# Limiting the number of row gathers in flight in the gpsimd sum pass

A Trainium2 kernel in raw Bass, reviewed for correctness before it was run.

## The reference

~~~python
import numpy as np
import jax
import jax.numpy as jnp
def _softmax(x, axis=-1):
    return jax.nn.softmax(x, axis=axis)
def _gelu(x):
    return jax.nn.gelu(x, approximate=True)
def _silu(x):
    return jax.nn.silu(x)
def _sigmoid(x):
    return jax.nn.sigmoid(x)
def _layernorm(x, axis=-1, eps=1e-05):
    m = jnp.mean(x, axis=axis, keepdims=True)
    v = jnp.var(x, axis=axis, keepdims=True)
    return (x - m) / jnp.sqrt(v + eps)
def _scatter_add(tgt, idx, src, axis=0):
    return tgt.at[idx].add(src)
def _segment_sum(src, seg, n):
    return jax.ops.segment_sum(src, seg, n)
kernel_name = 'mk_gnn_preln_d4_gnn_r8_c6f7a5'
def setup_inputs(seed: int=0):
    np.random.seed(seed)
    _w = jnp.asarray
    def _rec_inputs():
        import jax
        import jax.numpy as jnp
        _gk = jax.random.key(seed)
        x = -0.0001006 + 1 * jax.random.normal(jax.random.fold_in(_gk, 1), (6250, 96), jnp.float32)
        src = jax.random.randint(jax.random.fold_in(_gk, 2), (200000,), 0, 6250, jnp.int32)
        dst = jax.random.randint(jax.random.fold_in(_gk, 3), (200000,), 0, 6250, jnp.int32)
        _o = jnp.argsort(dst, stable=True)
        src = src[_o]
        dst = dst[_o]
        edge_attr_32 = 0.000196303 + 1.00016 * jax.random.normal(jax.random.fold_in(_gk, 12), (200000, 32), jnp.float32)
        return (x, src, dst, edge_attr_32)
    x, src, dst, edge_attr_32 = _rec_inputs()
    def _L0_gnn_setup():
        import jax, jax.numpy as jnp
        import numpy as np
        N_NODES = 6250
        N_EDGES = 100000
        D = 96
        N_LAYERS = 3
        key = jax.random.key(seed)
        ks = jax.random.split(key, 8)
        s = 1.0 / np.sqrt(D)
        x = jax.random.normal(ks[0], (N_NODES, D), dtype=jnp.float32)
        edge_index = jax.random.randint(ks[1], (2, N_EDGES), 0, N_NODES, dtype=jnp.int32)
        W_in = jax.random.normal(ks[2], (D, D), dtype=jnp.float32) * s
        b_in = jnp.zeros((D,), dtype=jnp.float32)
        gcn_W = jax.random.normal(ks[3], (N_LAYERS, D, D), dtype=jnp.float32) * s
        gcn_b = jnp.zeros((N_LAYERS, D), dtype=jnp.float32)
        W_out = jax.random.normal(ks[4], (D, D), dtype=jnp.float32) * s
        b_out = jnp.zeros((D,), dtype=jnp.float32)
        return {'x': x, 'edge_index': edge_index, 'W_in': W_in, 'b_in': b_in, 'gcn_W': gcn_W, 'gcn_b': gcn_b, 'W_out': W_out, 'b_out': b_out}
    _L0_gnn_all = _L0_gnn_setup()
    _L0_gnn_in = {k: v for k, v in _L0_gnn_all.items() if k in ('W_in', 'b_in', 'gcn_W', 'gcn_b', 'W_out', 'b_out')}
    del _L0_gnn_all
    def _L1_gnn_setup():
        import jax, jax.numpy as jnp
        import numpy as np
        N = 6250
        E = 100000
        D = 96
        def _gcn_conv(x, W, b, src, dst, norm, n):
            h = x @ W
            msg = h[src] * norm[:, None]
            out = jax.ops.segment_sum(msg, dst, num_segments=n)
            return out + b
        key = jax.random.key(seed)
        ks = jax.random.split(key, 6)
        scale = 1.0 / np.sqrt(D)
        return {'x': jax.random.normal(ks[0], (N, D), jnp.float32), 'edge_index': jax.random.randint(ks[1], (2, E), 0, N, dtype=jnp.int64), 'W1': jax.random.normal(ks[2], (D, D), jnp.float32) * scale, 'b1': jnp.zeros((D,), jnp.float32), 'a1': jnp.full((1,), 0.25, jnp.float32), 'W2': jax.random.normal(ks[3], (D, D), jnp.float32) * scale, 'b2': jnp.zeros((D,), jnp.float32)}
    _L1_gnn_all = _L1_gnn_setup()
    _L1_gnn_in = {k: v for k, v in _L1_gnn_all.items() if k in ('W1', 'b1', 'a1', 'W2', 'b2')}
    del _L1_gnn_all
    def _L2_gnn_setup():
        import jax, jax.numpy as jnp
        import numpy as np
        N, E = (6250, 100000)
        ND, ED = (96, 32)
        def _gelu(x):
            return jax.nn.gelu(x, approximate=False)
        key = jax.random.key(seed)
        ks = jax.random.split(key, 16)
        s = lambda fan_in: 1.0 / np.sqrt(fan_in)
        inp = {'x': jax.random.normal(ks[0], (N, ND), jnp.float32), 'edge_index': jax.random.randint(ks[1], (2, E), 0, N, jnp.int32), 'edge_attr': jax.random.normal(ks[2], (E, ED), jnp.float32), 'mW1': jax.random.uniform(ks[3], (ND + ED, ND), jnp.float32, -s(ND + ED), s(ND + ED)), 'mb1': jnp.zeros((ND,), jnp.float32), 'mW2': jax.random.uniform(ks[4], (ND, ND), jnp.float32, -s(ND), s(ND)), 'mb2': jnp.zeros((ND,), jnp.float32), 'gW1': jax.random.uniform(ks[5], (ND + ED, ND), jnp.float32, -s(ND + ED), s(ND + ED)), 'gb1': jnp.zeros((ND,), jnp.float32), 'gW2': jax.random.uniform(ks[6], (ND, 1), jnp.float32, -s(ND), s(ND)), 'gb2': jnp.zeros((1,), jnp.float32), 'uW1': jax.random.uniform(ks[7], (2 * ND, ND), jnp.float32, -s(2 * ND), s(2 * ND)), 'ub1': jnp.zeros((ND,), jnp.float32), 'uW2': jax.random.uniform(ks[8], (ND, ND), jnp.float32, -s(ND), s(ND)), 'ub2': jnp.zeros((ND,), jnp.float32), 'ln_g': jnp.ones((ND,), jnp.float32), 'ln_b': jnp.zeros((ND,), jnp.float32)}
        return inp
    _L2_gnn_all = _L2_gnn_setup()
    _L2_gnn_in = {k: v for k, v in _L2_gnn_all.items() if k in ('mW1', 'mb1', 'mW2', 'mb2', 'gW1', 'gb1', 'gW2', 'gb2', 'uW1', 'ub1', 'uW2', 'ub2', 'ln_g', 'ln_b')}
    del _L2_gnn_all
    def _L3_gnn_setup():
        import jax, jax.numpy as jnp
        import numpy as np
        N_NODES = 6250
        N_EDGES = 100000
        D_MODEL = 96
        HEADS = 4
        key = jax.random.key(seed)
        ks = jax.random.split(key, 6)
        scale = 1.0 / np.sqrt(D_MODEL)
        return {'embeds': jax.random.normal(ks[0], (N_NODES, D_MODEL), dtype=jnp.float32), 'qW': jax.random.normal(ks[1], (D_MODEL, D_MODEL), dtype=jnp.float32) * scale, 'kW': jax.random.normal(ks[2], (D_MODEL, D_MODEL), dtype=jnp.float32) * scale, 'vW': jax.random.normal(ks[3], (D_MODEL, D_MODEL), dtype=jnp.float32) * scale, 'rows': jax.random.randint(ks[4], (N_EDGES,), 0, N_NODES, dtype=jnp.int32), 'cols': jax.random.randint(ks[5], (N_EDGES,), 0, N_NODES, dtype=jnp.int32)}
    _L3_gnn_all = _L3_gnn_setup()
    _L3_gnn_in = {k: v for k, v in _L3_gnn_all.items() if k in ('qW', 'kW', 'vW')}
    del _L3_gnn_all
    return {'x': x, 'src': src, 'dst': dst, 'edge_attr_32': edge_attr_32, 'L0_gnn_W_in': _L0_gnn_in['W_in'], 'L0_gnn_b_in': _L0_gnn_in['b_in'], 'L0_gnn_gcn_W': _L0_gnn_in['gcn_W'], 'L0_gnn_gcn_b': _L0_gnn_in['gcn_b'], 'L0_gnn_W_out': _L0_gnn_in['W_out'], 'L0_gnn_b_out': _L0_gnn_in['b_out'], 'L1_gnn_W1': _L1_gnn_in['W1'], 'L1_gnn_b1': _L1_gnn_in['b1'], 'L1_gnn_a1': _L1_gnn_in['a1'], 'L1_gnn_W2': _L1_gnn_in['W2'], 'L1_gnn_b2': _L1_gnn_in['b2'], 'L2_gnn_mW1': _L2_gnn_in['mW1'], 'L2_gnn_mb1': _L2_gnn_in['mb1'], 'L2_gnn_mW2': _L2_gnn_in['mW2'], 'L2_gnn_mb2': _L2_gnn_in['mb2'], 'L2_gnn_gW1': _L2_gnn_in['gW1'], 'L2_gnn_gb1': _L2_gnn_in['gb1'], 'L2_gnn_gW2': _L2_gnn_in['gW2'], 'L2_gnn_gb2': _L2_gnn_in['gb2'], 'L2_gnn_uW1': _L2_gnn_in['uW1'], 'L2_gnn_ub1': _L2_gnn_in['ub1'], 'L2_gnn_uW2': _L2_gnn_in['uW2'], 'L2_gnn_ub2': _L2_gnn_in['ub2'], 'L2_gnn_ln_g': _L2_gnn_in['ln_g'], 'L2_gnn_ln_b': _L2_gnn_in['ln_b'], 'L3_gnn_qW': _L3_gnn_in['qW'], 'L3_gnn_kW': _L3_gnn_in['kW'], 'L3_gnn_vW': _L3_gnn_in['vW']}
def reference(x, src, dst, edge_attr_32, L0_gnn_W_in, L0_gnn_b_in, L0_gnn_gcn_W, L0_gnn_gcn_b, L0_gnn_W_out, L0_gnn_b_out, L1_gnn_W1, L1_gnn_b1, L1_gnn_a1, L1_gnn_W2, L1_gnn_b2, L2_gnn_mW1, L2_gnn_mb1, L2_gnn_mW2, L2_gnn_mb2, L2_gnn_gW1, L2_gnn_gb1, L2_gnn_gW2, L2_gnn_gb2, L2_gnn_uW1, L2_gnn_ub1, L2_gnn_uW2, L2_gnn_ub2, L2_gnn_ln_g, L2_gnn_ln_b, L3_gnn_qW, L3_gnn_kW, L3_gnn_vW):
    import jax
    import jax.numpy as jnp
    def _L0_gnn_ref(x, edge_index, W_in, b_in, gcn_W, gcn_b, W_out, b_out):
        import jax, jax.numpy as jnp
        import numpy as np
        N_NODES = 6250
        N_EDGES = 100000
        D = 96
        N_LAYERS = 3
        N = x.shape[0]
        loop = jnp.arange(N, dtype=edge_index.dtype)
        row = jnp.concatenate([edge_index[0], loop])
        col = jnp.concatenate([edge_index[1], loop])
        deg = jax.ops.segment_sum(jnp.ones_like(col, dtype=x.dtype), col, num_segments=N)
        dinv = jnp.where(deg > 0, jax.lax.rsqrt(deg), 0.0)
        norm = (dinv[row] * dinv[col])[:, None]
        def gcn_conv(h, W, b):
            hw = h @ W.T
            msg = norm * hw[row]
            out = jax.ops.segment_sum(msg, col, num_segments=N)
            return out + b
        h = jax.nn.relu(x @ W_in.T + b_in)
        for l in range(N_LAYERS):
            h = h + jax.nn.relu(gcn_conv(h, gcn_W[l], gcn_b[l]))
        return h @ W_out.T + b_out
    def _L1_gnn_ref(x, edge_index, W1, b1, a1, W2, b2):
        import jax, jax.numpy as jnp
        import numpy as np
        N = 6250
        E = 100000
        D = 96
        def _gcn_conv(x, W, b, src, dst, norm, n):
            h = x @ W
            msg = h[src] * norm[:, None]
            out = jax.ops.segment_sum(msg, dst, num_segments=n)
            return out + b
        n = x.shape[0]
        loop = jnp.arange(n, dtype=edge_index.dtype)
        src = jnp.concatenate([edge_index[0], loop])
        dst = jnp.concatenate([edge_index[1], loop])
        ones = jnp.ones(src.shape[0], dtype=x.dtype)
        deg = jax.ops.segment_sum(ones, dst, num_segments=n)
        dinv = jnp.where(deg > 0, jax.lax.rsqrt(deg), 0.0)
        norm = dinv[src] * dinv[dst]
        h = _gcn_conv(x, W1, b1, src, dst, norm, n)
        h = jnp.where(h > 0, h, a1 * h)
        h = _gcn_conv(h, W2, b2, src, dst, norm, n)
        return h
    def _L2_gnn_ref(x, edge_index, edge_attr, mW1, mb1, mW2, mb2, gW1, gb1, gW2, gb2, uW1, ub1, uW2, ub2, ln_g, ln_b):
        import jax, jax.numpy as jnp
        import numpy as np
        N, E = (6250, 100000)
        ND, ED = (96, 32)
        def _gelu(x):
            return jax.nn.gelu(x, approximate=False)
        src, dst = (edge_index[0], edge_index[1])
        edge_input = jnp.concatenate([x[src], edge_attr], axis=-1)
        messages = _gelu(edge_input @ mW1 + mb1) @ mW2 + mb2
        gates = jax.nn.sigmoid(_gelu(edge_input @ gW1 + gb1) @ gW2 + gb2)
        aggregated = jax.ops.segment_sum(messages * gates, dst, num_segments=x.shape[0])
        combined = jnp.concatenate([x, aggregated], axis=-1)
        update = _gelu(combined @ uW1 + ub1) @ uW2 + ub2
        h = x + update
        mu = jnp.mean(h, axis=-1, keepdims=True)
        var = jnp.mean(jnp.square(h - mu), axis=-1, keepdims=True)
        return (h - mu) * jax.lax.rsqrt(var + 1e-05) * ln_g + ln_b
    def _L3_gnn_ref(embeds, qW, kW, vW, rows, cols):
        import jax, jax.numpy as jnp
        import numpy as np
        N_NODES = 6250
        N_EDGES = 100000
        D_MODEL = 96
        HEADS = 4
        nvar, d = embeds.shape
        dh = d // HEADS
        e = rows.shape[0]
        q = (embeds[rows] @ qW).reshape(e, HEADS, dh)
        k = (embeds[cols] @ kW).reshape(e, HEADS, dh)
        v = (embeds[cols] @ vW).reshape(e, HEADS, dh)
        scores = jnp.clip(jnp.einsum('ehd,ehd->eh', q, k), -10.0, 10.0)
        exp_s = jnp.exp(scores)
        norms = jax.ops.segment_sum(exp_s, rows, num_segments=nvar)[rows]
        w = exp_s / (norms + 1e-08)
        res = jax.ops.segment_sum(w[:, :, None] * v, rows, num_segments=nvar).reshape(nvar, d)
        return embeds + res
    edge_index = jnp.stack([src, dst])
    h = jnp.maximum(_layernorm(x, axis=-1), 0.0)
    x = x + _L0_gnn_ref(h, edge_index, L0_gnn_W_in, L0_gnn_b_in, L0_gnn_gcn_W, L0_gnn_gcn_b, L0_gnn_W_out, L0_gnn_b_out)
    h = jnp.maximum(_layernorm(x, axis=-1), 0.0)
    x = x + _L1_gnn_ref(h, edge_index, L1_gnn_W1, L1_gnn_b1, L1_gnn_a1, L1_gnn_W2, L1_gnn_b2)
    h = jnp.maximum(_layernorm(x, axis=-1), 0.0)
    x = x + _L2_gnn_ref(h, edge_index, edge_attr_32, L2_gnn_mW1, L2_gnn_mb1, L2_gnn_mW2, L2_gnn_mb2, L2_gnn_gW1, L2_gnn_gb1, L2_gnn_gW2, L2_gnn_gb2, L2_gnn_uW1, L2_gnn_ub1, L2_gnn_uW2, L2_gnn_ub2, L2_gnn_ln_g, L2_gnn_ln_b)
    h = jnp.maximum(_layernorm(x, axis=-1), 0.0)
    x = x + _L3_gnn_ref(h, L3_gnn_qW, L3_gnn_kW, L3_gnn_vW, src, dst)
    return x
_drawn_inputs = setup_inputs
def setup_inputs(seed=0):
    import zlib
    import numpy as np
    out = dict(_drawn_inputs(seed))
    spreads = {'L0_gnn_b_in': (0.0, 0.1),
     'L0_gnn_gcn_b': (0.0, 0.1),
     'L0_gnn_b_out': (0.0, 0.1),
     'L1_gnn_b1': (0.0, 0.1),
     'L1_gnn_b2': (0.0, 0.1),
     'L2_gnn_mb1': (0.0, 0.1),
     'L2_gnn_mb2': (0.0, 0.1),
     'L2_gnn_gb1': (0.0, 2.0),
     'L2_gnn_ub1': (0.0, 0.429),
     'L2_gnn_ub2': (0.0, 0.1),
     'L2_gnn_ln_g': (1.0, 0.2),
     'L2_gnn_ln_b': (0.0, 0.1)}
    factors = {'L2_gnn_gW1': 8.0, 'L2_gnn_gW2': 8.0}
    for name, (base, spread) in spreads.items():
        noise = np.random.default_rng([zlib.crc32(name.encode()), seed]).standard_normal(out[name].shape)
        drawn = base * np.exp(spread * noise) if base else spread * noise
        out[name] = jnp.asarray(drawn.astype(out[name].dtype))
    for name, factor in factors.items():
        out[name] = (out[name] * factor).astype(out[name].dtype)
    return out
~~~

## The kernel before

This version passed the check below.

Parts that the change does not touch are left out, as marked.

~~~python
from contextlib import ExitStack
import numpy as np
import concourse.bass as bass
from concourse import mybir
F32 = mybir.dt.float32
BF16 = mybir.dt.bfloat16
F16 = mybir.dt.float16
I32 = mybir.dt.int32
ALU = mybir.AluOpType
ACT = mybir.ActivationFunctionType
AX_X = mybir.AxisListType.X
N = 6250
EDGES = 200000
D = 96
ED = 32
HEADS = 4
DH = D // HEADS
P = 128
TILES = -(-N // P)
NPAD = TILES * P
FULL = N // P
REST = N - FULL * P
GRP = 4
GROUPS = -(-TILES // GRP)
CH = P
U = 14
ITER = -(-EDGES // (CH * 2 * U))
STEPS = ITER * 2 * U
E = CH * STEPS
BATCHES = 2 * ITER
PADS = E - EDGES
assert PADS % (NPAD - N) == 0
EG = 4
UG = -(-U // EG)
PIECES = 4
BANKS = 7
assert U == 2 * BANKS
ROOM = 16
SLOTS_E = 2
PACK = 5
PACKS = -(-2 * U // PACK)
ADDS = PACKS
MW = D + 1
AW = D + HEADS
ACCS = 3
TRASH = P
AROWS = 50 * P
assert AROWS >= NPAD + TRASH
LAGS = 64
LISTS_FROM = 4
DHI = 20
GD = 8
WIN = 3 * P
SETS = 7
GRPS = TILES * P // GD
QG = GRPS // SETS
PER = P // GD
ROW = 392
KEYS = GD * TILES
SUB = 2
SUBS = GD // SUB
HOMES = 4
MARK = 4
assert PER // MARK == HOMES
START = 2
RUNS = PER * SUBS
KSTEP = SUB + 1
assert SUB * LAGS <= P
DEPTH = 4
assert QG * SETS == GRPS and QG <= P and E % ROW == 0
PARTS = 2
TOP_BITS = 14
ONE_BIT = float(1 << 23)
BOUNDED = ("W_in_T", "gcn_T0", "gcn_T1", "gcn_T2", "W_out_T", "L1_gnn_W1", "L1_gnn_W2")
HEADS_TOP, HEADS_UNIT = 4.0, 64.0
assert D * HEADS_TOP * HEADS_UNIT < 32768.0
HALF = (TILES + 1) // 2
DEEP = 6
assert TILES % DEEP == 1 and DEEP % 2 == 0
GW = 3 * D
BIASES = ["L0_gnn_b_in", "L0_gnn_b_out", "L1_gnn_b1", "L1_gnn_b2", "L2_gnn_mb1", "L2_gnn_gb1", "L2_gnn_mb2",
          "L2_gnn_ub1", "L2_gnn_ub2", "L2_gnn_ln_g", "L2_gnn_ln_b"]
WEIGHTS = ["W_in_T", "gcn_T0", "gcn_T1", "gcn_T2", "W_out_T", "L1_gnn_W1", "L1_gnn_W2", "mW1_x", "gW1_x",
           "L2_gnn_mW2", "uW1_x", "uW1_a", "L2_gnn_uW2", "L3_gnn_qW", "L3_gnn_kW", "L3_gnn_vW"]
C_ID, C_TRI, C_IOTA = 0, P, 2 * P
C_BEFORE = C_IOTA + GRP * P
C_TRASH = C_BEFORE + P
C_GRP = C_TRASH + 1
C_BOUND = C_GRP + GROUPS
C_OPEN = C_BOUND + SETS
C_SPARE = C_OPEN + 1
C_W = C_SPARE + 1
ZERO_ROW = E + 1
CONVS = 5
GATE, ATTEND = CONVS, CONVS + 1
AHEAD = 3
FAST_STAGES = 4 + 4 * GROUPS + 1
HW = 32
SB = GRP * P
LAG = 3
SLOTS = 4
MT = 7
CHUNKS = TILES // MT
RING = 3
assert CHUNKS * MT == TILES
STEPS_A = [(b, (d,)) for b in range(GROUPS - 1) for d in range(TILES)]
STEPS_A += [(GROUPS - 1, tuple(range(MT * c + lo, MT * c + hi))) for c in range(CHUNKS) for lo, hi in ((0, GRP), (GRP, MT))]
FIRST_A = [b * TILES for b in range(GROUPS)] + [len(STEPS_A)]
assert MT - GRP <= GRP and (NPAD - (GROUPS - 1) * SB) * GRP <= SB
HIGH, LOW = float(np.exp(np.float32(10.0))), float(np.exp(np.float32(-10.0)))
def shape_constants():
    c = np.zeros((P, C_W), np.float32)
    c[:, C_ID:C_ID + P] = np.eye(P)
    c[:, C_TRI:C_TRI + P] = np.triu(np.ones((P, P)))
    c[:, C_IOTA:C_IOTA + GRP * P] = np.arange(GRP * P)
    c[:, C_BEFORE:C_BEFORE + P] = np.tril(np.ones((P, P)), -1)
    c[:, C_TRASH] = NPAD + np.arange(P)
    c[:, C_GRP:C_GRP + GROUPS] = np.arange(GROUPS) * GRP * P
    c[:, C_BOUND:C_BOUND + SETS] = GD * (np.arange(SETS) * QG + np.arange(P)[:, None])
    c[:, C_SPARE] = E + 2 * np.arange(P)
    c[:, C_OPEN] = STEPS * (np.arange(P) + 1) - 1 - c[:, C_SPARE]
    return c
def build(nc, x, src, dst, row_heads, src_rows, dst_rows, edge_t, consts, weights, bias, gcn_b, scalars, gate_w, mg_edge, qk_w, out):
    def dram(name, shape, dt=F32):
        return nc.dram_tensor(name, shape, dt, kind="Internal").ap()
    table = dram("table", (NPAD, D))
    table_mg = dram("table_mg", (NPAD, 2 * D))
    table_q = dram("table_q", (NPAD, D))
    table_kv = dram("table_kv", (NPAD, 2 * D))
    run_m = dram("run_m", (E + 2 * P, AW))
    node_deg = dram("node_deg", (NPAD,))
    node_ends = dram("node_ends", (NPAD,), I32)
    adj = dram("adj", (TILES << DHI, 1), F16)
    adj_v = adj.rearrange("(d p s n) o -> d p (s n o)", d=TILES, p=P, n=P)
    acc_d = [dram(f"acc{a}", (AROWS, AW)) for a in range(ACCS)]
    def by_chunk(ap):
        return ap.rearrange("(p s) f -> p s f", p=CH)
    def by_tile(ap):
        return ap.rearrange("(t p) f -> p t f", p=P)
    with ExitStack() as ctx:
        def sb(name, shape, dt=F32):
            return ctx.enter_context(nc.sbuf_tensor(name, shape, dt))
        def ps(name, shape, dt=F32):
            return ctx.enter_context(nc.psum_tensor(name, shape, dt))
        def sem(name):
            return ctx.enter_context(nc.semaphore(name))
        X = sb("X", [P, TILES, D])
        H = sb("H", [P, TILES, D])
        T = sb("T", [P, TILES, D])
        VA = sb("VA", [P, TILES * (D + AW)])
        V = VA[:, 0:TILES * D].rearrange("p (t f) -> p t f", t=TILES)
        AGG = VA[:, TILES * D:].rearrange("p (t f) -> p t f", t=TILES)
        KV = VA[:, 0:TILES * 2 * D].rearrange("p (t f) -> p t f", t=TILES)
        GA = sb("GA", [P, 2 * ROOM * (GW + 2 * D)])
        G = GA[:, 0:2 * U * GW].rearrange("p (h u f) -> p h u f", h=2, u=U)
        A = GA[:, 2 * U * GW:2 * U * (GW + 2 * D)].rearrange("p (h u f) -> p h u f", h=2, u=U)
        R = sb("R", [CH, 2, U, AW])
        Mr = sb("M", [CH, ROOM, AW])
        M = Mr[:, 0:U, :]
        EA = sb("EA", [P, 2, UG, CH])
        keep = sb("keep", [CH, STEPS])
        si = [sb(f"si{h}", [CH, U], I32) for h in (0, 1)]
        di = [sb(f"di{h}", [CH, U], I32) for h in (0, 1)]
        ai = [sb(f"ai{h}", [CH, U], I32) for h in (0, 1)]
        flags = sb("flags", [CH, 4])
        tops = sb("tops", [P, TILES])
        scales = sb("scales", [P, CONVS, 2])
        dinv_s = sb("dinv_s", [P, TILES])
        limits = sb("limits", [P, 12])
        bounds_w = sb("bounds_w", [1, len(BOUNDED) + 1])
        flag = sb("flag", [P, 1], I32)
        small = sb("small", [CH, 4, U * HEADS])
        C = sb("C", [P, C_W])
        W_all = sb("W", [P, len(WEIGHTS), D])
        W = W_all[0:D, :, :]
        W_sums = W_all[0:MW, WEIGHTS.index("L2_gnn_mW2"), :]
        B = sb("B", [P, len(BIASES) + 3, D])
        gw2 = sb("gw2", [P, D])
        sc = sb("sc", [P, 2])
        BD = sb("BD", [P, EG, 2, D])
        hT_sums = sb("hT", [P, 2, GRP * P])
        hT = hT_sums[0:D, :, :]
        b_in = sb("b_in", [D, 1])
        deg = sb("deg", [P, TILES])
        dinv = sb("dinv", [P, TILES])
        has_in = sb("has_in", [P, TILES])
        ends = sb("ends", [P, TILES], I32)
        st = sb("st", [P, 5, TILES])
        lastg = sb("lastg", [CH, GROUPS])
        open_c = sb("open_c", [CH, 1])
        open_at = sb("open_at", [CH, 1], I32)
        scratch = AGG[:, :, :].rearrange("p t f -> p (t f)")
        sources = scratch[:, 0:STEPS].bitcast(I32)
        dst_hi = scratch[0:CH, STEPS:2 * STEPS]
        dst_lo = scratch[0:CH, 2 * STEPS:3 * STEPS]
        g_flat = G[:, :, :, :].rearrange("p h u f -> p (h u f)")
        a_flat = GA[:, 2 * U * GW:]
        lo_bits = [a_flat[0:CH, h * U * P // 2:(h + 1) * U * P // 2].bitcast(BF16).rearrange("p (u f) -> p u f", u=U)
                   for h in (0, 1)]
        hi_bits = [g_flat[0:CH, h * 1024:h * 1024 + U * 64 // 2].bitcast(BF16).rearrange("p (u f) -> p u f", u=U)
                   for h in (0, 1)]
        h_flat = H[:, :, :].rearrange("p t f -> p (t f)")
        v_flat = V[:, :, :].rearrange("p t f -> p (t f)")
        wide = STEPS + 2 * LAGS
        key_d = a_flat[0:CH, SETS * WIN:SETS * WIN + wide].bitcast(I32)
        hT_all = g_flat[0:D, 2 * U * GW - NPAD:]
        zeros = a_flat[:, SETS * WIN + wide:SETS * WIN + wide + AROWS // P * AW // 2]
        below_h = a_flat[0:QG, 0:SETS * WIN // 2].bitcast(mybir.dt.float16).rearrange("p (s f) -> p s f", s=SETS)
        below_2 = a_flat[0:QG, SETS * WIN // 2:SETS * WIN * 3 // 4].bitcast(mybir.dt.float16).rearrange("p (s f) -> p s f", s=SETS)
        below_4 = a_flat[0:QG, SETS * WIN * 3 // 4:SETS * WIN * 7 // 8].bitcast(mybir.dt.float16).rearrange("p (s f) -> p s f", s=SETS)
        place_h = a_flat[0:QG, SETS * WIN + wide:SETS * WIN * 3 // 2 + wide].bitcast(mybir.dt.float16).rearrange("p (s f) -> p s f", s=SETS)
        real_d = key_d[:, LAGS:LAGS + STEPS]
        r_flat = R[:, :, :, :].rearrange("p h u f -> p (h u f)")
        va = VA[:, :]
        t_flat = T[:, :, :].rearrange("p t f -> p (t f)")
        ea_flat = EA[:, :, :, :].rearrange("p h g e -> p (h g e)")
        spread = ea_flat[:, 0:6 * TILES].rearrange("p (t k) -> p t k", k=6)
        s_flat = small[:, :, :].rearrange("p k u -> p (k u)")
        def sets(ap, at, n):
# ... lines 220 to 368 left out
        sources_landed = sem("sources_landed")
        rows_landed = [sem(f"rows_landed{h}") for h in (0, 1)]
        rows_added = sem("rows_added")
        sums_ready = [sem(f"sums_ready{h}") for h in (0, 1)]
# ... lines 373 to 529 left out
            def load_edges(h, i):
                if not first(i):
                    sp.wait_ge(edge_added, i * (2 * UG) + UG * (h - 1))
                passed(sp, sp_passed)
                sp.dma_start(EA[:, h, :, :], edge_t[:, bass.ds(i * (2 * UG) + UG * h, UG), :]
                             ).then_inc(edge_landed[h], 16)
            def sum_pass():
                def load_batch(k):
                    if k >= 2:
                        sp.wait_ge(edge_product, PACKS * (k - 1))
                    sp.dma_start(EA[:, k % 2, :, :], edge_t[:, UG * k:UG * (k + 1), :]).then_inc(edge_landed[k % 2], 16)
                load_batch(0)
                load_batch(1)
                sp.wait_ge(rows_cleared, 1)
                sp.dma_start(run_m[E:E + 2 * P, :].rearrange("(p k) f -> p k f", k=2), R[:, 1, 0:2, :]
                             ).then_inc(spares_stored, 16)
                for k in range(BATCHES):
                    if k + 2 < BATCHES:
                        load_batch(k + 2)
                    sp.wait_ge(sums_ready[k % 2], k // 2 + 1)
                    sp.dma_start(by_chunk(run_m[0:E, :])[:, U * k:U * (k + 1), :], R[:, k % 2, :, :]
                                 ).then_inc(sums_stored[k % 2], 16)
            def place_nodes():
                by_set = "(s q k) -> q s k"
                sp.wait_ge(nodes_counted, 1)
                sp.dma_start(node_deg.rearrange(by_set, s=SETS, k=GD), deg_n).then_inc(nodes_stored, 16)
                sp.dma_start(node_ends.rearrange(by_set, s=SETS, k=GD), ends_n).then_inc(nodes_stored, 16)
                sp.wait_ge(nodes_stored, 32)
                sp.dma_start(deg[:, :], node_deg.rearrange("(t p) -> p t", p=P), allow_slow_non_contiguous=True
                             ).then_inc(nodes_landed, 16)
                sp.wait_ge(nodes_landed, 16)
                sp.dma_start(ends[:, :], node_ends.rearrange("(t p) -> p t", p=P), allow_slow_non_contiguous=True
                             ).then_inc(nodes_landed, 16)
            def store_adjacency():
                def store(d, b):
                    sp.wait_ge(counts_moved, d * PER + PER)
                    passed(sp, sp_passed)
                    sp.dma_start(adj_v[bass.ds(d, 1), :, 0:TILES * P].rearrange("o p f -> (o p) f"), blk[b]
                                 ).then_inc(adj_stored[b], 16)
                tiles(sp, store, 0)
                for b in (0, 1):
                    sp.wait_ge(adj_stored[b], 16 * ((TILES + 1 - b) // 2))
            def load_blocks(n):
                m = n - 1
                def load(d, b, r):
                    for c, (lo, hi) in enumerate(((0, HALF), (HALF, TILES))):
                        if not isinstance(d, int) or m * TILES + d >= DEEP:
                            sp.wait_ge(block_used, d * 2 + (m * TILES * 2 + c + 1 - 2 * DEEP))
                        passed(sp, sp_passed)
                        sp.dma_start(blk[b][:, lo * P:hi * P], adj_v[bass.ds(d, 1), :, lo * P:hi * P].rearrange(
                            "o p f -> (o p) f")).then_inc(block_landed[b][c], 16)
                if m == 0:
                    sp.wait_ge(conv_ready, TILES)
                deep_tiles(load, sp, m)
            def scatter_pass(n, stored):
                key_rows = src_rows if n == ATTEND else dst_rows
                def lists(h, i):
                    load_src(h, i, lists_landed)
                    sp.dma_start(di[h][:, :], dst_c[:, at_batch(i, h)]).then_inc(lists_landed[h], 16)
                    sp.dma_start(krow[:, h, :, :], key_rows[at_batch(i, h), :].unsqueeze(0).to_broadcast((CH, U, CH))
                                 ).then_inc(krow_landed[h], 16)
                    if n == GATE:
                        load_edges(h, i)
                sp.wait_ge(table_stored, 16 * GROUPS * stored)
                if n:
                    sp.wait_ge(zeros_wanted, n)
                    clear_sums()
                lists(0, 0)
                lists(1, 0)
                def body(i):
                    for h in (0, 1):
                        sp.wait_ge(gathered[n][h], (i + 1) * (16 * U * (2 if n == ATTEND else 1)))
                        passed(sp, sp_passed)
                        sp.wait_ge(targets_ready, i * 2 + (1 + h + n * 2 * ITER))
                        passed(sp, sp_passed)
                        for a in range(ACCS):
                            wait(sp, scattered[n][a], i * (32 * acc_steps(a)) + 16 * acc_steps(a) * h)
                            passed(sp, sp_passed)
                        lists(h, i + 1)
                body(0)
                with sp.Fori(1, ITER - 1) as i:
                    body(i)
                for a in range(ACCS):
                    sp.wait_ge(scattered[n][a], 16 * acc_steps(a) * 2 * ITER)
                sp.wait_ge(comb_ready, 2 * ITER * (n + 1))
                for k, piece in enumerate(pieces):
                    for a, to in enumerate((scratch, g_flat, a_flat)):
                        sp.dma_start(to[:, 0:TILES * AW].rearrange("p (t f) -> p t f", t=TILES)[:, piece, :],
                                     by_tile(acc_d[a][0:NPAD, :])[:, piece, :]).then_inc(acc_landed[k], 16)
            def masks(m):
                b, c = m // CHUNKS, m % CHUNKS
                if m == 0:
                    sp.wait_ge(nodes_ready, FAST_STAGES)
                elif m < RING:
                    sp.wait_ge(nodes_free, 2)
                else:
                    sp.wait_ge(mask_ready, masked_through(m - RING))
                sp.dma_start(mk[m % RING][:, :, 0:across(b)],
                             adj_v[MT * c:MT * (c + 1), :, b * SB:b * SB + across(b)].rearrange("t p f -> p t f")
                             ).then_inc(mask_landed[m % RING], 16)
            def put_out(k):
                sp.wait_ge(out_ready, k + 1)
                full = slice(GRP * k, min(GRP * k + GRP, FULL))
                if full.stop > full.start:
                    sp.dma_start(by_tile(out[0:FULL * P, :])[:, full, :], X[:, full, :]).then_inc(out_stored, 16)
            def attention():
                for b in range(GROUPS):
                    for c in range(CHUNKS):
                        masks(b * CHUNKS + c)
                        if c == 5 and b:
                            put_out(b - 1)
                put_out(GROUPS - 1)
                sp.dma_start(out[FULL * P:N, :], X[0:REST, FULL, :]).then_inc(out_stored, 16)
                sp.wait_ge(out_stored, 16 * GROUPS)
            def way(fast):
                if fast:
                    store_adjacency()
                else:
                    sp.wait_ge(cleared, 1)
                    clear_sums(first=True)
                for n in range(CONVS):
                    if not fast:
                        put_tables(n + 1, (table, T))
                        scatter_pass(n, n + 1)
                    elif n:
                        load_blocks(n)
                k, stored = (1, 0) if fast else (CONVS + 1, CONVS)
                if fast:
                    sp.wait_ge(nodes_settled, 1)
                    sp.dma_start(sources, src_c).then_inc(sources_landed, 16)
                put_tables(k, (table_mg[:, 0:D], T), (table_mg[:, D:2 * D], V))
                if fast:
                    sum_pass()
                    sp.dma_start(Wqk, qk_w).then_inc(weights_landed, 16)
                    attention()
                    return
                scatter_pass(GATE, stored + 2)
                put_tables(k + 1, (table_q, T), (table_kv, KV))
                scatter_pass(ATTEND, stored + 4)
                for k, piece in enumerate(pieces):
                    sp.wait_ge(out_ready, k + 1)
                    full = slice(piece.start, min(piece.stop, FULL))
                    sp.dma_start(by_tile(out[0:FULL * P, :])[:, full, :], X[:, full, :]).then_inc(out_stored, 16)
                sp.dma_start(out[FULL * P:N, :], X[0:REST, FULL, :]).then_inc(out_stored, 16)
                sp.wait_ge(out_stored, 16 * (PIECES + 1))
            place_nodes()
            both_ways(sp, way)
        @block.gpsimd
        def _(pool):
            def gather(to, of, at, s):
                pool.indirect_dma_start(out=to, out_offset=None, in_=of,
                                        in_offset=bass.IndirectOffsetOnAxis(ap=at, axis=0)).then_inc(s, 16)
            pool.wait_ge(finds_wanted, 1)
            for k in range(SETS):
                gather(found[:, k, :], dst.rearrange("(r c) -> r c", c=ROW), row_i[:, k:k + 1], dst_found)
            pool.wait_ge(finds_wanted, 2)
            for k in range(SETS):
                gather(win_d[:, k, :], dst.unsqueeze(1), base_i[:, k:k + 1], dst_found)
            pool.wait_ge(finds_wanted, 3)
            for k in range(SETS):
                for j in range(SUBS):
                    n = k * SUBS + j
                    gather(win_s[:, k, j * P:(j + 1) * P], src.unsqueeze(1), runs_at[:, n:n + 1], sources_found)
            def add_biases():
                def add_bias(d):
                    pool.wait_ge(terms_added, d + 4)
                    if not isinstance(d, int):
                        passed(pool, pool_passed)
                    pair = T[:, bass.ds(d, 2), :]
                    bias_row = B[:, len(BIASES):len(BIASES) + 1, :].to_broadcast([P, 2, D])
                    pool.tensor_tensor(pair, pair, bias_row, ALU.add).then_inc(biased, 2)
                add_bias(0)
                with pool.Fori(1, (TILES - 3) // 2) as i:
                    add_bias(i * 2)
            def sum_pass():
                pool.wait_ge(sources_landed, 16)
                pool.wait_ge(table_stored, 16 * GROUPS * 2)
                for k in range(2 * ITER):
                    wait(pool, rows_added, ADDS * (k - 1))
                    for j in range(U):
                        gather(rows[:, k % 2, j, :], table_mg, sources[:, U * k + j:U * k + j + 1], rows_landed[k % 2])
                pool.wait_ge(sums_ready[1], ITER)
                pool.indirect_dma_start(out=run_m, out_offset=bass.IndirectOffsetOnAxis(ap=open_at[:, 0:1], axis=0),
                                        in_=R[:, 1, U - 1, :], in_offset=None, compute_op=ALU.add).then_inc(open_added, 16)
                pool.wait_ge(nodes_landed, 32)
                for h in (0, 1):
                    pool.wait_ge(sums_stored[h], 16 * ITER)
                pool.wait_ge(open_added, 16)
                for t in range(TILES):
                    gather(AGG[:, t, :], run_m, ends[:, t:t + 1], ends_landed[t // GRP])
            def scatter_pass(n, stored):
                def gathers(h, i):
                    if not first(i):
                        pool.wait_ge(gathered_used[h], i + n * ITER)
                    pool.wait_ge(lists_landed[h], (i + (n * ITER + 1)) * 32)
                    passed(pool, pool_passed)
                    of = table if n < CONVS else table_mg if n == GATE else table_q
                    for j in range(U):
                        gather(G[0:CH, h, j, 0:of.shape[1]], of, si[h][:, j:j + 1], gathered[n][h])
                        if n == ATTEND:
                            gather(G[0:CH, h, j, D:3 * D], table_kv, di[h][:, j:j + 1], gathered[n][h])
                def scatters(h, i):
                    pool.wait_ge(comb_ready, i * 2 + (1 + h + n * 2 * ITER))
                    passed(pool, pool_passed)
                    for j in range(U):
                        a = j % ACCS
                        before = i * (32 * acc_steps(a)) + 16 * (h * acc_steps(a) + j // ACCS)
                        if not isinstance(before, int) or before > 0:
                            pool.wait_ge(scattered[n][a], before)
                            passed(pool, pool_passed)
                        pool.indirect_dma_start(out=acc_d[a],
                                                out_offset=bass.IndirectOffsetOnAxis(ap=ai[h][:, j:j + 1], axis=0),
                                                in_=R[:, h, j, :], in_offset=None,
                                                compute_op=ALU.add).then_inc(scattered[n][a], 16)
                pool.wait_ge(table_stored, 16 * GROUPS * stored)
                pool.wait_ge(zeros_landed, 16 * ACCS * (n + 1))
                gathers(0, 0)
                gathers(1, 0)
                scatters(0, 0)
                with pool.Fori(1, ITER) as i:
                    gathers(0, i)
                    scatters(1, i + (-1))
                    gathers(1, i)
                    scatters(0, i)
                scatters(1, ITER - 1)
            def attention():
                pool.wait_ge(gelu_wanted, 1)
                pool.memset(Vt[:, :, :, DH + 1:], 0.0).then_inc(values_cleared, 1)
                pool.tensor_copy(ident_b, C[:, C_ID:C_ID + P]).then_inc(values_cleared, 1)
                pool.drain()
                pool.memset(Vt[:, :, :, DH:DH + 1], 1.0).then_inc(values_cleared, 1)
                for g in range(GROUPS):
                    n_t = len(tiles_of(g))
                    group = slice(GRP * g, GRP * g + n_t)
                    pool.wait_ge(scaled_ready, g + 1)
                    pool.tensor_tensor(H[:, group, :], H[:, group, :], B[:, BIASES.index("L2_gnn_ln_g"), :].unsqueeze(1)
                                       .to_broadcast([P, n_t, D]), ALU.mult).then_inc(weighted, 1)
                for g in range(GROUPS):
                    group = slice(GRP * g, GRP * g + len(tiles_of(g)))
                    pool.wait_ge(nodes_ready, FAST_STAGES + g)
                    op = pool.tensor_tensor(X[:, group, :], X[:, group, :], H[:, group, :], ALU.add)
                op.then_inc(nodes_free, 1)
                for n in range(len(STEPS_A)):
                    for pair in (0, 1):
                        e = slot[n % SLOTS][:, 2 * pair:2 * pair + 2, 0:cols_of(n)]
                        pool.wait_ge(exps_ready, 3 * n + 2 * pair + 1)
                        pool.tensor_scalar(e, e, HIGH, LOW, ALU.min, ALU.max).then_inc(clipped, 1)
            def way(fast):
                if fast:
                    add_biases()
                    sum_pass()
                    attention()
                else:
                    pool.memset(zeros, 0.0).then_inc(cleared, 1)
                    pool.wait_ge(hT_ready, 2 * GROUPS)
                    for n in range(CONVS):
                        scatter_pass(n, n + 1)
                    scatter_pass(GATE, CONVS + 2)
                    scatter_pass(ATTEND, CONVS + 4)
            both_ways(pool, way)
        @block.tensor
        def _(pe):
            pe.wait_ge(inputs_landed, 16 * n_inputs)
            pe.wait_ge(consts_landed, 32)
            ident = C[:, C_ID:C_ID + P]
            at = {}
            def turn_limits(step):
                pe.wait_ge(flags_ready, (2, 3, 4)[step])
                if step == 0:
                    mm = pe.matmul(p_top[0:n_top, 0:D], limits[0:D, 0:n_top], ident[0:D, 0:D], start=True, stop=True)
                elif step == 1:
                    mm = pe.matmul(p_top[0:1, P:P + n_top], limits[0:n_top, n_top:n_top + 1], ident[0:n_top, 0:n_top],
                                   start=True, stop=True)
                else:
                    mm = pe.matmul(p_top[:, 2 * P:2 * P + 4], C[0:1, C_TRI:C_TRI + P], limits[0:1, 2:6], start=True,
                                   stop=True)
                mm.then_inc(flags_summed, 1)
            def first_layer():
                def turn(g):
                    pe.wait_ge(nodes_ready, g + 1)
                    wait(pe, hT_ready, g - 1)
                    for t in tiles_of(g):
                        o = (t - GRP * g) * P
                        mm = pe.transpose(p_tr[g % 2][0:D, o:o + P], H[:, t, :], ident)
                    mm.then_inc(turned, 1)
                turn(0)
                for g in range(GROUPS):
                    if g + 1 < GROUPS:
                        turn(g + 1)
                    if g >= GROUPS - 2:
                        turn_limits(g - (GROUPS - 2))
                    wait(pe, product_used, g - 1)
                    pe.wait_ge(hT_ready, g + 1)
                    pe.matmul(p_mm[g % 2][0:D, 0:across(g)], W[:, WEIGHTS.index("W_in_T"), :], hT[:, g % 2, 0:across(g)],
                              start=True, stop=True).then_inc(product, 1)
            def second_layer(listed):
                pe.wait_ge(product_used, GROUPS)
                for g in range(GROUPS):
                    wait(pe, product_used, at["mm"] - 1)
                    for t in tiles_of(g):
                        o = t - GRP * g
                        mm = pe.matmul(p_mm[at["mm"] % 2][:, o * D:(o + 1) * D], hT_all[:, t * P:(t + 1) * P],
                                       W[:, WEIGHTS.index("gcn_T0"), :], start=True, stop=True)
                    mm.then_inc(product, 1)
                    at["mm"] += 1
                    wait(pe, hT_ready, at["turn"] + g - 1)
                    for t in tiles_of(g):
                        o = t - GRP * g
                        mm = pe.transpose(p_tr[g % 2][:, o * D:(o + 1) * D], hT_all[:, t * P:(t + 1) * P], ident[0:D, 0:D])
                    mm.then_inc(turned, 1)
                    if listed and g >= GROUPS - SETS:
                        turn_lists(g - (GROUPS - SETS))
                at["turn"] += GROUPS
            first_layer()
            pe.wait_ge(flags_ready, 1)
            pe.matmul(p_e[2][:, 0:1], C[0:CH, C_TRI + P - 1:C_TRI + P].to_broadcast((CH, P)), flags[:, 2:3],
                      start=True, stop=True).then_inc(flags_summed, 1)
            turn_limits(2)
            def degrees():
                counts = p_e[0][:, 0:TILES]
                def count(i, h, first=False, last=False):
                    pe.wait_ge(onehot_ready, i * 2 + (1 + h))
                    for j in range(U):
                        mm = pe.matmul(counts, lo_bits[h][:, j, :], hi_bits[h][:, j, 0:TILES],
                                       start=first and j == 0, stop=last and j == U - 1)
                    mm.then_inc(onehot_used, 1)
                count(0, 0, first=True)
                count(0, 1)
                with pe.Fori(1, ITER - 1) as i:
                    count(i, 0)
                    count(i, 1)
                count(ITER - 1, 0)
                count(ITER - 1, 1, last=True)
                pe.wait_ge(deg_ready, 1)
                pe.matmul(p_e[1][:, 0:TILES], C[:, C_TRI:C_TRI + P], deg[:, :], start=True, stop=True)
                pe.matmul(p_e[2][:, 0:TILES], C[:, C_TRI + P - 1:C_TRI + P].to_broadcast((P, P)), deg[:, :],
                          start=True, stop=True).then_inc(cum_ready, 1)
            def turn_lists(s):
                pe.wait_ge(lists_ready, s + 1)
                for k in (2 * s, 2 * s + 1):
                    wait(pe, lists_kept, k - 3)
                    of = (src_lo, keys)[k % 2][:, s, :]
                    for c in range(SUBS):
                        mm = pe.matmul(p_e[k % 4][:, c * QG:(c + 1) * QG], of[:, c * P:(c + 1) * P], ident_h[0:QG, 0:QG],
                                       start=True, stop=True)
                    mm.then_inc(lists_turned, 1)
            def count_pairs():
                pe.wait_ge(parts_ready, GROUPS)
                pe.wait_ge(lists_kept, 2 * SETS)
                def conv(d, b, tiles_in):
                    for s in tiles_in:
                        mm = pe.matmul(p_tr[b][:, 0:PARTS * D], blk[b][:, s * P:(s + 1) * P],
                                       parts[:, s, :, :].rearrange("p k f -> p (k f)"), start=s == 0, stop=s == TILES - 1)
                        if s == 0:
                            pe.matmul(p_tr[b][:, 0:PARTS * D], ident_h,
                                      parts[:, bass.ds(d, 1), :, :].rearrange("p o k f -> p (o k f)"), start=False, stop=False)
                        if s == TILES - 1:
                            mm.then_inc(conv_ready, 1)
                def count(d, b):
                    for g in range(PER):
                        if g == START and not first(d):
# ... lines 891 to 1471 left out
        def _(dve):
# ... lines 1473 to 1906 left out
            def sum_pass():
# ... lines 1908 to 1910 left out
                def add_rows(n):
                    dve.wait_ge(rows_landed[n % 2], 16 * U * (n // 2 + 1))
                    of = rows[:, n % 2, :, :].rearrange("p u f -> p (u f)")
                    for b in range(PACKS):
# ... lines 1915 to 2199 left out
def kernel(**inputs):
# ... lines 2201 to 2229 left out
    for name, v in arrays.items():
        v = np.ascontiguousarray(v)
        feed[f"in_{name}"] = v
        args.append(nc.dram_tensor(f"in_{name}", v.shape, mybir.dt.from_np(v.dtype), kind="ExternalInput").ap())
    args.append(nc.dram_tensor("out_x", (N, D), F32, kind="ExternalOutput").ap())
# ... lines 2235 to 2238 left out
~~~

## The change

The fast path's `sum_pass` on the gpsimd queue fetches table rows with 14 indirect DMAs per batch over 112 batches. The change bounds how many of these are outstanding: before gather number `U * k + j` is issued, the queue waits until the gather `IN_FLIGHT` = 4 places earlier has landed. It reuses the two existing `rows_landed` semaphores and computes each threshold from the earlier gather's batch and its place in that batch. The data path, the index columns and the consumer's waits stay as they were.

~~~diff
--- before.py
+++ after.py
@@ -35,8 +35,9 @@
 PIECES = 4
 BANKS = 7
 assert U == 2 * BANKS
 ROOM = 16
+IN_FLIGHT = 4
 SLOTS_E = 2
 PACK = 5
 PACKS = -(-2 * U // PACK)
 ADDS = PACKS
@@ -706,8 +707,11 @@
                 pool.wait_ge(table_stored, 16 * GROUPS * 2)
                 for k in range(2 * ITER):
                     wait(pool, rows_added, ADDS * (k - 1))
                     for j in range(U):
+                        m = U * k + j - IN_FLIGHT
+                        if m >= 0:
+                            pool.wait_ge(rows_landed[m // U % 2], 16 * (U * (m // (2 * U)) + m % U + 1))
                         gather(rows[:, k % 2, j, :], table_mg, sources[:, U * k + j:U * k + j + 1], rows_landed[k % 2])
                 pool.wait_ge(sums_ready[1], ITER)
                 pool.indirect_dma_start(out=run_m, out_offset=bass.IndirectOffsetOnAxis(ap=open_at[:, 0:1], axis=0),
                                         in_=R[:, 1, U - 1, :], in_offset=None, compute_op=ALU.add).then_inc(open_added, 16)
~~~

## The check

The check is the build for the chip, then a run in the instruction-level simulator with its race detector on. The run must end, and the outputs must be finite and agree with the reference within bounds. The ways it can end:

A. it passes
B. a data race: two accesses to the same memory (SBUF, PSUM or DRAM) that nothing orders, a PSUM bank conflict among them
C. a semaphore race: a wait that different increments can meet, or an increment or clear that is not ordered with a wait and can change what the wait sees
D. deadlock or hang: instructions wait on each other for ever, whether the build finds the cycle, the simulator stops, or the run times out
E. NaN or inf turns up in an output or on the way
F. wrong values: finite, but they differ from the reference by more than the check allows
G. a read of memory that was never written or still holds another tile's data, or an access out of bounds
H. the build refuses the kernel: no space, an operand or instruction that the hardware rules do not allow, or a check of the builder such as low-precision accumulation
I. the chip stops the program with an error

## The review, before the run

**Sizes.** `ITER` = ceil(200000 / 3584) = 56, so there are 112 batches of `U` = 14 and 1568 gathers. Parity `k % 2` selects the half of `rows` and the semaphore. Each gather adds 16 when complete.

**Deadlock.** The new wait concerns gather `m`, which the same queue issued four gathers earlier, so its completion depends on nothing later. The batch gate `wait(pool, rows_added, ADDS * (k - 1))` needs batches 0 to k-2 added. All their gathers were issued before that gate. No cycle.

**Threshold arithmetic.** `m // U % 2` is the parity of gather m's batch. `U * (m // (2 * U)) + m % U + 1` counts the gathers on that semaphore up to and including m. For m = 13 it gives 14, so 224. For m = 28 it gives 15, so 240. The maximum is 16·14·56 = 12544, which `add_rows` already waits for. No threshold is unreachable, and the guard `m >= 0` removes the negative indices.

**Buffers.** `rows[:, k % 2, j, :]` is rewritten only after the `rows_added` gate, as before. The vector engine reads it after `dve.wait_ge(rows_landed[n % 2], 16 * U * (n // 2 + 1))`. That is the complete count for its batch, and the next batch of that parity is not issued until this one is added. `sources` is covered by `sources_landed` and `table_mg` by `table_stored`. The last column read is 1567, inside `STEPS` = 1568. No shape, dtype or numeric operation changes.

**What each new wait proves.** This is the place that deserves the least trust. At k = 0, j = 4, m is 0 and the queue waits for `rows_landed[0] >= 16`. Gathers 0, 1, 2 and 3 have all been issued, all increment `rows_landed[0]`, and nothing orders their completions. Any one of the four can supply the 16.

On the chip it need not be a single gather. The Trainium skill's page on DMA bandwidth and descriptors says that each of the 16 engines posts its own +1 and that DMAs on one queue are not ordered in completion. It also says that two DMAs in flight on one semaphore can meet an intermediate threshold before the earlier one has landed. Four increments from each of four gathers would also make 16.

The pattern repeats. For j = 4 to 13, gathers m+1 to m+3 are on the same semaphore and may be in flight. For j = 0 to 2 of a later batch, the remaining gathers of the previous batch are. Only j = 3 with k ≥ 1 is exact: m is the last of its batch, and the next batch of that parity is not yet issued. Of 1564 new waits, 111 are exact and 1453 can be met by different increments.

**Does anything else close this?** No line orders the gathers of one batch, or of two neighbouring batches, among themselves except these waits. The `rows_added` gate acts once per batch. The data stays safe because `add_rows` waits for the full count, so values should not change. A detector that judges the wait itself does not depend on that.

The rest of the kernel avoids this form. `ends_landed[t // GRP]`, `acc_landed[k]`, `block_landed[b][c]` and `mask_landed[m % RING]` give separate semaphores to pieces or ring slots. `place_nodes` puts `sp.wait_ge(nodes_landed, 16)` between two DMAs that share a semaphore. `scatters` waits for every earlier increment of `scattered[n][a]` before issuing the next.

The remaining way to pass is that the detector treats completions of one gpsimd queue as ordered. The care taken elsewhere argues against it.

**Chances.** A 0.20, B 0.02, C 0.74, D 0.01, E 0.00, F 0.01, G 0.00, H 0.01, I 0.01.

Forecast: C

## The result

The version failed with a semaphore race.

~~~text
SemaphoreRace: Pool (I-2683) waits for semaphore $153 rows_landed0 >= 16, which can be met by Pool (I-2671) (incremented it to 16) and also by Pool (I-2680) (incremented it to 64): on hardware the wait may pass after either.
~~~

## The repair

A later version passed the same check. Against the failing version:

~~~diff
--- before.py
+++ after.py
@@ -30,19 +30,18 @@
 BATCHES = 2 * ITER
 PADS = E - EDGES
 assert PADS % (NPAD - N) == 0
 EG = 4
 UG = -(-U // EG)
 PIECES = 4
 BANKS = 7
 assert U == 2 * BANKS
 ROOM = 16
-IN_FLIGHT = 4
 SLOTS_E = 2
 PACK = 5
 PACKS = -(-2 * U // PACK)
 ADDS = PACKS
 MW = D + 1
 AW = D + HEADS
 ACCS = 3
 TRASH = P
 AROWS = 50 * P
@@ -702,22 +701,23 @@
                 add_bias(0)
                 with pool.Fori(1, (TILES - 3) // 2) as i:
                     add_bias(i * 2)
             def sum_pass():
                 pool.wait_ge(sources_landed, 16)
                 pool.wait_ge(table_stored, 16 * GROUPS * 2)
                 for k in range(2 * ITER):
                     wait(pool, rows_added, ADDS * (k - 1))
                     for j in range(U):
-                        m = U * k + j - IN_FLIGHT
-                        if m >= 0:
-                            pool.wait_ge(rows_landed[m // U % 2], 16 * (U * (m // (2 * U)) + m % U + 1))
                         gather(rows[:, k % 2, j, :], table_mg, sources[:, U * k + j:U * k + j + 1], rows_landed[k % 2])
+                        if j % BANKS == BANKS - 1:
+                            m = (SLOTS_E + 2) * U * 2 * D + BANKS * (2 * k + j // BANKS)
+                            pool.memset(GA[:, m:m + BANKS], 0.0)
+                pool.drain()
                 pool.wait_ge(sums_ready[1], ITER)
                 pool.indirect_dma_start(out=run_m, out_offset=bass.IndirectOffsetOnAxis(ap=open_at[:, 0:1], axis=0),
                                         in_=R[:, 1, U - 1, :], in_offset=None, compute_op=ALU.add).then_inc(open_added, 16)
                 pool.wait_ge(nodes_landed, 32)
                 for h in (0, 1):
                     pool.wait_ge(sums_stored[h], 16 * ITER)
                 pool.wait_ge(open_added, 16)
                 for t in range(TILES):
                     gather(AGG[:, t, :], run_m, ends[:, t:t + 1], ends_landed[t // GRP])
~~~

## Which parts matter

Each of these was run through the same check:

- only the part of the repair at lines 711 to 715 (from `m = U * k + j - IN_FLIGHT`) of the failing version: passed the check

## Why

**The cause.** The failing version adds one wait in front of most gathers:

`pool.wait_ge(rows_landed[m // U % 2], 16 * (U * (m // (2 * U)) + m % U + 1))`

It is meant to say "gather m has landed". What it tests is that a shared counter has reached a number. All 14 gathers of a batch add 16 to the same `rows_landed[k % 2]`, and up to three gathers issued after m may be in flight on it.

**How the message comes about.** On `rows_landed[0]` the threshold formula gives 16 only for m = 0, that is at k = 0, j = 4 (m = 14 gives 16 on `rows_landed[1]`). By then the queue has issued gathers 0 to 3, all on `rows_landed[0]`, and nothing in the code orders their completions.

The simulated run raised the semaphore to 16 with I-2671 and to 64 with I-2680. On a counter that starts at 0 and takes 16 per gather, these are the first and the fourth increments. Had the fourth landed first, it would have produced the 16 itself. The wait at I-2683 therefore has more than one possible setter, and the tool refuses it. This is the first new wait that the queue reaches.

The form recurs. For j = 4 to 13 the gathers m+1 to m+3 share the semaphore. For j = 0 to 2 with k ≥ 1, m is at place 10, 11 or 12 of the previous batch, and the rest of that batch may be outstanding. Only j = 3 with k ≥ 1 asks for everything issued so far on its semaphore, so only there is the wait exact. By count that leaves 1453 of the 1564 waits open to the same objection. The run printed only the first.

**What the repair does.** The three lines from `m = U * k + j - IN_FLIGHT` to the wait are deleted, and that removes the fault. The waits on `rows_landed` that remain in the printed text are those of `add_rows`, for `16 * U * (n // 2 + 1)`. That is the complete count of everything issued so far on that semaphore, since the next batch of the same parity is held by `wait(pool, rows_added, ADDS * (k - 1))`. This cures the race: the ambiguous wait is gone. It also gives up the bound of four gathers in flight.

The part of the repair at lines 711 to 715 passed alone, so deleting `IN_FLIGHT = 4` is tidying.

That part also holds two additions: a `pool.memset` of `BANKS` columns of `GA` after every seventh gather, and a `pool.drain()` after the loop. The race did not need them. Without the three lines the failing version is the earlier kernel plus an unused constant, and the earlier kernel passed with neither addition. What they are for, and whether the memset paces the queue, the evidence does not settle.

**Keeping the bound.** One semaphore for each in-flight slot would make the waits exact: gather n adds to slot `n % IN_FLIGHT` and first waits there for `16 * (n // IN_FLIGHT)`. At that moment one gather at most is outstanding on the slot. `add_rows` could then wait on all four slots. This is not run.

## On a chip

The wait could pass on a chip before gather m has landed: the Trainium skill's page on DMA bandwidth and descriptors says that each participating engine posts its own +1, that two DMAs in flight on one semaphore can fill an intermediate count early, and that DMAs on one queue are not ordered in completion. By the printed code the harm would be limited to the intended bound, with more than four gathers unfinished at once, because `add_rows` still waits for the full count of its batch before it reads `rows`. No chip run is shown.

## The review in hindsight

The forecast was right. The deciding step was to ask what each new wait proves instead of only whether its threshold is reachable: "At k = 0, j = 4, m is 0 and the queue waits for `rows_landed[0] >= 16`", with four gathers issued and "Any one of the four can supply the 16." The message names that semaphore, that threshold and two of those four increments.

The review kept this apart from the data path. It found the threshold arithmetic correct and the consumer's full-count wait sound, and did not let either stand as proof that the wait was unambiguous.

It left one question open, whether the detector treats completions of one gpsimd queue as ordered, and used the separate semaphores and the full waits elsewhere in the kernel as evidence against. The result settles that for these gathers. No real flaw shows.

## What to carry to other kernels

When a change adds a wait on a DMA semaphore for less than everything already issued on it, list every DMA that may be in flight there. If more than one could supply the last increment, the wait does not identify the DMA it was written for, however correct its threshold is. To throttle or to reuse slots, consider a semaphore for each in-flight slot with at most one DMA outstanding on it, or a wait for the full count of all that was issued, and in either case check that no later DMA on that semaphore can be issued before its threshold is reached. A safe data path does not excuse such a wait: this version failed the check although the consumer's own wait was for the complete count.
